# A change to a kernel

A Trainium2 kernel in raw Bass. Each change is traced through the code before it is run; then its result is given, and at the end why.

## The inputs

The reference program's inputs, by name, type and shape:

~~~text
L0_attn_x: float32 [4, 1024, 256]
L0_attn_time_decay: float32 [256]
L0_attn_time_first: float32 [256]
L0_attn_time_shift: float32 [1, 1, 256]
L0_attn_Wk: float32 [256, 256]
L0_attn_Wv: float32 [256, 256]
L0_attn_Wr: float32 [256, 256]
L0_attn_Wck: float32 [1024, 256]
L0_attn_Wcv: float32 [256, 1024]
L0_attn_Wcr: float32 [256, 256]
L0_attn_ln1_w: float32 [256]
L0_attn_ln1_b: float32 [256]
L0_attn_ln2_w: float32 [256]
L0_attn_ln2_b: float32 [256]
L0_ffn_We: float32 [8, 256, 256]
L0_ffn_be: float32 [8, 256]
L0_ffn_Wg: float32 [256, 8]
L0_ffn_bg: float32 [8]
~~~

## The kernel

This version passes the check below. Parts that the changes do not touch are left out, as marked.

~~~python
import concourse.bass as bass
from concourse import mybir
from contextlib import ExitStack
P = 128
B = 4
T = 1024
C = 256
KC = C // P
U = 512
TU = U // P
NU = B * T // U
E = 8
HID = 4 * C
HB = HID // P
Q = E // 2
EPS = 1e-5
KVR0 = 0
WG0 = KVR0 + KC * 3 * C
WE0 = WG0 + KC * E
WCK0 = WE0 + KC * E * C
WCR0 = WCK0 + KC * HID
WCV0 = WCR0 + KC * C
# ... lines 23 to 30 stand in the diff
    ALU, ACT = mybir.AluOpType, mybir.ActivationFunctionType
    x_u = x.rearrange("b (h t p) c -> (b h) p t c", h=T // U, p=P)
    out_u = out.rearrange("b (h t p) c -> (b h) p t c", h=T // U, p=P)
    with ExitStack() as ctx:
        def sb(name, shape, dt=f32):
            return ctx.enter_context(nc.sbuf_tensor(name, shape, dt))
        def sem(name):
            return ctx.enter_context(nc.semaphore(name))
        w_hi, w_lo = sb("w_hi", [P, WCV0], f32r), sb("w_lo", [P, WCV0], f32r)
        wcv_hi, wcv_lo = sb("wcv_hi", [P, WCOLS - WCV0], f32r), sb("wcv_lo", [P, WCOLS - WCV0], f32r)
        keep = sb("keep", [P, 2 * NU * TU * C])
        h2 = keep[:, 0:KC * NU * U].rearrange("p (k n) -> p k n", k=KC)
        z = keep[:, KC * NU * U:].rearrange("p (u n) -> p u n", u=NU)
        raw_a = keep[:, 0:KC * NU * U]
# ... lines 45 to 58 stand in the diff
        nrm2 = sb("nrm2", [P, TU * C])
        xnT_hi, xnT_lo = sb("xnT_hi", [P, KC, U], f32r), sb("xnT_lo", [P, KC, U], f32r)
        h = sb("h", [P, KC, U + 1])
        xx_hi, xx_lo = sb("xx_hi", [P, KC, U], f32r), sb("xx_lo", [P, KC, U], f32r)
        acc = sb("acc", [P, 2, TU * C])
        kg = sb("kg", [P, KC, U])
        vv = sb("vv", [P, KC, U])
        rr = sb("rr", [P, KC, U])
        ep = sb("ep", [P, 2, KC, U])
        sl = sb("sl", [P, KC, U + 1])
        mm = sb("mm", [P, KC, U + 1])
# ... lines 70 to 73 left out
        ve1, r1, nb1 = (sb(n, [P, 2, TU]) for n in ("ve1", "r1", "nb1"))
        half_neg = sb("half_neg", [P, 2, TU])
        ve3, r3, nb3 = (sb(n, [P, TU]) for n in ("ve3", "r3", "nb3"))
        lg, top = sb("lg", [P, TU, E]), sb("top", [P, TU, E])
# ... lines 78 to 89 stand in the diff
        kc_bank, rc_bank = bank[4:6], bank[2:4]
        out_bank = [bank[6:8], bank[0:2]]
        vec_loaded, be_loaded = sem("vec_loaded"), sem("be_loaded")
        w_loaded = [sem(f"w_loaded{i}") for i in range(5)]
        hi_split, lo_split = sem("hi_split"), sem("lo_split")
        ts_ready, consts_ready = sem("ts_ready"), sem("consts_ready")
# ... lines 96 to 117 stand in the diff
        m_ready, ep_clipped, s_ready, d_ready, aa_ready = (sem(n) for n in (
            "m_ready", "ep_clipped", "s_ready", "d_ready", "aa_ready"))
        wkv_own = sem("wkv_own")
        ln1_own, ve1_ready, nb1_ready = sem("ln1_own"), sem("ve1_ready"), sem("nb1_ready")
        h_first = sem("h_first")
        xxx_ready, xx_lo_ready = sem("xxx_ready"), sem("xx_lo_ready")
        g_ready, r1_ready, r3_ready = sem("g_ready"), sem("r1_ready"), sem("r3_ready")
        xn_ready, nrm_ready, z_ready = sem("xn_ready"), sem("nrm_ready"), sem("z_ready")
        a_ready = sem("a_ready")
        ep_own, ts_own = sem("ep_own"), sem("ts_own")
        v_used, y_own, y_ready = sem("v_used"), sem("y_own"), sem("y_ready")
# ... lines 129 to 148 left out
        def from_zero(eng, semaphore, value):
            if not isinstance(value, int) or value > 0:
                eng.wait_ge(semaphore, value)
        def stand_alone(eng, *waits):
            values = [n if isinstance(n, int) else eng.to_reg(n) for _, n in waits]
            eng.wait_ge(vec_loaded, 16)
            for (semaphore, _), n in zip(waits, values):
                from_zero(eng, semaphore, n)
# ... lines 157 to 162 left out
        xxx = nrm[:, :].rearrange("p (k n) -> p k n", k=KC)
        @block.sync
        def _(sp):
            sp.dma_start(xb[:, :].rearrange("p (t c) -> p t c", t=TU), x_u[0]).then_inc(x_loaded, 16)
            sp.dma_start(vec[:, :], vectors).then_inc(vec_loaded, 16)
# ... lines 168 to 174 stand in the diff
                sp.wait_ge(nrm_ready, u)
                sp.dma_start(xb[:, :].rearrange("p (t c) -> p t c", t=TU), x_u[u]).then_inc(x_loaded, 16)
            with sp.Fori(1, NU) as u:
                load_x(u)
            with sp.Fori(0, NU) as u:
                sp.wait_ge(out_ready, 2 * u + 2)
                sp.dma_start(out_u[u], z[:, u, :].rearrange("p (t c) -> p t c", t=TU)).then_inc(stored, 16)
            sp.wait_ge(stored, 16 * NU)
        @block.tensor
        def _(pe):
            mul = nc.tensor.matmul
            def wh(col, n=P):
                return w_hi[:, col:col + n]
            def wl(col, n=P):
                return w_lo[:, col:col + n]
# ... lines 190 to 199 stand in the diff
                    last.then_inc(hT_done, 1)
            def xn_transposes(u):
                pe.wait_ge(xn_ready, u + 1)
                for k in range(KC):
                    pe.wait_ge(kv_read, 4 * u + k + 1)
# ... lines 205 to 208 left out
            def project(u, ps, i):
                for k in range(KC):
                    col = KVR0 + k * 3 * C + i * P
                    mul(ps[:, :], wh(col), xx_hi[:, k, :], start=(k == 0), stop=False)
                    mul(ps[:, :], wh(col), xx_lo[:, k, :], start=False, stop=False)
                    last = mul(ps[:, :], wl(col), xx_hi[:, k, :], start=False, stop=(k == KC - 1))
                return last
            def project_kv(u, i):
# ... lines 217 to 260 stand in the diff
                            last = nc.tensor.transpose(ring[YT_F[i]][:, at:at + P],
                                                       ep[:, 0, k, t * P:(t + 1) * P], ident)
                    last.then_inc(yT_done, 1)
            def h2_transposes(u):
                pe.wait_ge(nrm2_ready, u + 1)
                for k in range(KC):
                    pe.wait_ge(x1_ready, 2 * u + k + 1)
                    for t in range(TU):
# ... lines 269 to 288 stand in the diff
                from_zero(pe, moe_added, 32 * u + max(2 * (f - 2), 0))
                ps = moe_bank[f % 3]
                ts = slice(t * P, (t + 1) * P)
                for k in range(KC):
                    col = WE0 + k * E * C + q * 2 * C
                    mul(ps[:, :], xnT_hi[:, k, ts], wh(col, 2 * C), start=(k == 0), stop=False)
                    mul(ps[:, :], xnT_hi[:, k, ts], wl(col, 2 * C), start=False, stop=False)
                    last = mul(ps[:, :], xnT_lo[:, k, ts], wh(col, 2 * C), start=False, stop=(k == KC - 1))
                last.then_inc(moe_done, 1)
# ... lines 298 to 321 stand in the diff
            for i in range(4):
                project_kv(0, i)
            step(0, first=True)
# ... lines 325 to 330 left out
            def hidden(u, par, j):
# ... lines 332 to 335 left out
                ps = kc_bank[j % 2]
                for k in range(KC):
                    col = WCK0 + k * HID + j * P
# ... lines 339 to 342 left out
            def receptance(u, par, i):
                from_zero(pe, rc_ready, 2 * u + i - 1)
                for t in (2 * i, 2 * i + 1):
                    ps = rc_bank[i][:, (t % 2) * C:(t % 2 + 1) * C]
                    ts = slice(t * P, (t + 1) * P)
                    for k in range(KC):
                        col = WCR0 + k * C
# ... lines 350 to 353 left out
            def values(u, par, j):
# ... lines 355 to 359 left out
                for t in range(TU):
                    ps = out_bank[par][t // 2][:, (t % 2) * C:(t % 2 + 1) * C]
                    ts = slice(t * P, (t + 1) * P)
                    col = slice(j * C, (j + 1) * C)
# ... lines 364 to 387 left out
        def _(act):
            act_fn = nc.scalar.activation
            def split_hi(i):
                act.wait_ge(w_loaded[i], 16)
                for hi, _, src in parts(*CHUNKS[i]):
                    act_fn(hi, src, ACT.Copy).then_inc(hi_split, 1)
            def h_read(u):
                act.wait_ge(h_first, u + 1)
                for k in range(KC):
                    act.wait_ge(hT_done, 2 * u + k + 1)
                    act_fn(h[:, k, 1:U + 1], ring[HT_F[k]][:, :], ACT.Identity,
                           bias=v(V_LN1B, k), scale=v(V_LN1W, k)).then_inc(h_ready, 1)
            def xx_split(u):
                act.wait_ge(xxx_ready, 2 * u + 2)
                from_zero(act, r_done, 2 * u)
                act_fn(xx_hi[:, :, :], xxx, ACT.Copy).then_inc(xx_hi_ready, 1)
            def xn_read(u):
# ... lines 405 to 436 stand in the diff
                act_fn(sl[:, :, 1:U + 1], sl[:, :, 1:U + 1], ACT.Ln).then_inc(ln_ready, 1)
            def exp_d(u):
                act.wait_ge(d_ready, u + 1)
                act_fn(ep[:, 0], kg[:, :, :], ACT.Exp).then_inc(ed_ready, 1)
                act_fn(ep[:, 1], kg[:, :, :], ACT.Exp, scale=-1.0).then_inc(ed_ready, 1)
            def sigmoid_d(u):
                act.wait_ge(aa_ready, 2 * u + 2)
                for k in range(KC):
                    act_fn(ep[:, 1, k, :], kg[:, k, :], ACT.Sigmoid, bias=v(V_U, k)).then_inc(sg_ready, 1)
            def h2_read(u):
                for k in range(KC):
                    act.wait_ge(h2T_done, 2 * u + k + 1)
                    act_fn(h2[:, k, u * U:(u + 1) * U] if isinstance(u, int) else h2[:, k, bass.ds(u * U, U)],
# ... lines 450 to 456 stand in the diff
                                  bias=nb3[:, t:t + 1], scale=r3[:, t:t + 1])
                last.then_inc(nrm2_ready, 1)
            def copy_xn(u):
                stand_alone(act, (xn_ready, u + 1))
                act_fn(z[:, u, :], xn[:, :], ACT.Copy).then_inc(z_copied, 1)
            def keep_x(u, par):
                act.wait_ge(x_loaded, 16 * (u + 1))
                from_zero(act, z_ready, u - 1)
                act_fn(acc[:, par, :], xb[:, :], ACT.Copy).then_inc(x_kept, 1)
# ... lines 466 to 505 stand in the diff
                step(2 * i + 1, 1)
                step(2 * i + 2, 0)
# ... lines 508 to 542 left out
        def _(dve):
            tt, ts_, stt = nc.vector.tensor_tensor, nc.vector.tensor_scalar, nc.vector.scalar_tensor_tensor
            scan = nc.vector.tensor_tensor_scan
            copy = nc.vector.tensor_copy
            def tile(buf, t, n=1):
                return buf[:, t * C:(t + n) * C]
            def split_lo(i):
                dve.wait_ge(hi_split, SPLIT[i])
                for hi, lo, src in parts(*CHUNKS[i]):
                    tt(lo, src, hi, ALU.subtract).then_inc(lo_split, 1)
            def ln1_stats(u):
                dve.wait_ge(x_loaded, 16 * (u + 1))
                for t in range(TU):
                    nc.vector.bn_stats(st1[:, t, :], tile(xb, t)).then_inc(ln1_own, 1)
            def ln1_variances(u):
                stand_alone(dve, (ln1_own, 8 * u + 4))
                for t in range(TU):
                    nc.vector.bn_aggr(mv1[:, t, :], st1[:, t, :]).then_inc(ln1_own, 1)
                dve.wait_ge(ln1_own, 8 * u + 8)
                ts_(ve1[:, 0, :], mv1[:, :, 1], EPS, None, ALU.add).then_inc(ve1_ready, 1)
                ts_(ve1[:, 1, :], mv1[:, :, 1], 1.0 + EPS, EPS * EPS, ALU.mult, ALU.add).then_inc(ve1_ready, 1)
# ... lines 564 to 567 left out
            def h_column(start):
                if start:
                    copy(h[:, :, 0], vec[:, V_TS:V_TS + KC]).then_inc(h_first, 1)
                else:
                    copy(h[:, :, 0], h[:, :, U]).then_inc(h_first, 1)
            def xxx_mix(u, next_starts, last=False):
                for k in range(KC):
                    dve.wait_ge(a_ready, 2 * u + k + 1)
                    stt(xxx[:, k, :], h[:, k, 0:U], tsd[:, 1, k:k + 1], xxx[:, k, :],
                        ALU.mult, ALU.add).then_inc(xxx_ready, 1)
# ... lines 578 to 595 stand in the diff
                dve.wait_ge(gates_own, 13 * u + 4)
                tt(dif[:, :], top[:, :, 0], top[:, :, 1], ALU.subtract).then_inc(dif_ready, 1)
                for t in range(TU):
                    nc.vector.max_index(idx[:, t, :], top[:, t, :], lg[:, t, :]).then_inc(gates_own, 1)
                dve.wait_ge(gates_own, 13 * u + 8)
                copy(idxf[:, :, :], idx[:, :, 0:2]).then_inc(gates_own, 1)
                dve.wait_ge(gates_own, 13 * u + 9)
# ... lines 603 to 625 stand in the diff
                a = tile(acc[:, par], t)
                stt(a, moe_bank[f % 3][:, n * C:(n + 1) * C], gate[:, t, 2 * q + n:2 * q + n + 1], a,
                    ALU.mult, ALU.add).then_inc(moe_added, 1)
            def add_experts(u, par, f):
                add_expert(u, par, f, 0)
                add_expert(u, par, f, 1)
            def add_y(u):
                dve.wait_ge(z_copied, u + 1)
                for i in range(2):
                    dve.wait_ge(yT_done, 2 * u + i + 1)
                    zi = z[:, u, 2 * i * C:2 * (i + 1) * C]
                    tt(zi, zi, ring[YT_F[i]][:, :], ALU.add).then_inc(x1_ready, 1)
            def ln2_stats(u):
# ... lines 639 to 644 stand in the diff
                dve.wait_ge(ln2_own, 8 * u + 8)
                ts_(ve3[:, :], mv2[:, :, 1], EPS, None, ALU.add).then_inc(ve3_ready, 1)
            def ln2_coefficients(u):
                dve.wait_ge(r3_ready, u + 1)
                stt(nb3[:, :], mv2[:, :, 0], -1.0, r3[:, :], ALU.mult, ALU.mult).then_inc(nb3_ready, 1)
            def wkv_max(u, start):
                from_zero(dve, g_ready, u)
                if start:
                    nc.vector.memset(mm[:, :, 0], 0.0).then_inc(wkv_own, 1)
                else:
                    copy(mm[:, :, 0], mm[:, :, U]).then_inc(wkv_own, 1)
                dve.wait_ge(wkv_own, 4 * u + 1)
                for k in range(KC):
                    dve.wait_ge(kv_read, 4 * u + k + 1)
                    scan(mm[:, k, 1:U + 1], kg[:, k, :], zero1[:, 0:1].to_broadcast([P, U]),
                         mm[:, k, 0:1], ALU.max, ALU.max).then_inc(m_ready, 1)
            def wkv_clip(u):
                dve.wait_ge(eg_ready, 2 * u + 2)
                ts_(ep[:, :, :, :], ep[:, :, :, :], 1.0, None, ALU.min).then_inc(ep_clipped, 1)
                dve.wait_ge(ep_clipped, u + 1)
            def wkv_carry(u, start):
                if start:
                    nc.vector.memset(sl[:, :, 0], 0.0).then_inc(wkv_own, 1)
                    nc.vector.memset(s_last[:, :], 1.0).then_inc(wkv_own, 1)
                else:
                    copy(sl[:, :, 0], sl[:, :, U]).then_inc(wkv_own, 2)
            def wkv_sum(u):
                dve.wait_ge(wkv_own, 4 * u + 3)
                for k in range(KC):
                    scan(sl[:, k, 1:U + 1], ep[:, 1, k, :], ep[:, 0, k, :], s_last[:, k:k + 1],
                         ALU.mult, ALU.add).then_inc(m_ready, 1)
                dve.wait_ge(m_ready, 4 * u + 4)
                copy(s_last[:, :], sl[:, :, U]).then_inc(s_ready, 1)
# ... lines 678 to 680 left out
            def wkv_clip_a(u, start):
# ... lines 682 to 686 left out
                else:
                    copy(aa[:, :, 0], aa[:, :, U]).then_inc(wkv_own, 1)
            def wkv_cv(u):
                dve.wait_ge(kv_read, 4 * u + 4)
                stt(ep[:, 0], ep[:, 0], 1.0, vv[:, :, :], ALU.min, ALU.mult).then_inc(ep_own, 1)
            def wkv_aa(u):
                dve.wait_ge(ep_own, 2 * u + 2)
                dve.wait_ge(wkv_own, 4 * u + 4)
                for k in range(KC):
# ... lines 696 to 754 stand in the diff
            ln1_variances(0)
            ts_row = vec[:, V_TS:V_TS + KC]
            ts_(tsd[:, 0, :], ts_row, 1.0, None, ALU.add).then_inc(ts_ready, 1)
            ts_(tsd[:, 1, :], ts_row, -1.0, None, ALU.mult).then_inc(ts_ready, 1)
            ts_(tsd[:, 2, :], ts_row, -1.0, 1.0, ALU.mult, ALU.add).then_inc(ts_ready, 1)
            h_column(True)
            ln1_coefficients(0)
            split_lo(0)
# ... lines 763 to 769 stand in the diff
            step(0, 0, True, first=True)
            with dve.Fori(0, (NU - 4) // 2) as i:
                step(2 * i + 1, 1, False)
                step(2 * i + 2, 0, True)
            step(NU - 3, 1, False)
            step(NU - 2, 0, True, second_last=True)
            step(NU - 1, 1, False, last=True)
            add_y(NU - 1)
            ln2_stats(NU - 1)
            ln2_coefficients(NU - 1)
            x2_hi, x2_lo = (xx_hi, xnT_hi), (xx_lo, xnT_lo)
            def x2_mix(u, half):
                dve.wait_ge(h2_ready, 2 * NU)
                from_zero(dve, x2_hi_ready, u)
                for k in range(KC):
                    ts_(xxx[:, k, :], h2[:, k, bass.ds(u * U, U)], tsd[:, 2, k:k + 1], None,
                        ALU.mult).then_inc(x2_own, 1)
# ... lines 787 to 830 left out
        def _(pool):
            tt, ts_ = nc.gpsimd.tensor_tensor, nc.gpsimd.tensor_scalar
            def tile(buf, t):
                return buf[:, t * C:(t + 1) * C]
# ... lines 835 to 842 left out
            def make_xn(u):
                stand_alone(pool, (xnT_done, 2 * u), (z_copied, u))
                for t in range(TU):
                    last = ts_(tile(xn, t), tile(xb, t), r1[:, 0, t:t + 1], nb1[:, 0, t:t + 1],
                               ALU.mult, ALU.add)
                last.then_inc(xn_ready, 1)
            def scale_h(u):
                for k in range(KC):
                    stand_alone(pool, (h_ready, 2 * u + k + 1), (hT_done, 2 * u + 2))
                    ts_(xxx[:, k, :], h[:, k, 1:U + 1], tsd[:, 0, k:k + 1], 0.0,
                        ALU.mult, ALU.add).then_inc(a_ready, 1)
            def make_g(u):
                pool.wait_ge(m_ready, 4 * u + 2)
# ... lines 856 to 868 stand in the diff
                pool.wait_ge(sg_ready, 2 * u + 2)
                tt(ep[:, 0], ep[:, 0], ep[:, 1], ALU.mult).then_inc(y_own, 1)
                pool.wait_ge(y_own, 2 * u + 1)
                tt(ep[:, 0], ep[:, 0], aa[:, :, 0:U], ALU.add).then_inc(y_own, 1)
# ... lines 873 to 894 stand in the diff
                step(2 * i + 2, 0)
            step(NU - 3, 1)
            step(NU - 2, 0, second_last=True)
# ... lines 898 to 906 left out
def kernel(**inputs):
# ... lines 908 to 917 left out
    kvr = np.concatenate([a["attn_Wk"].T, a["attn_Wv"].T, a["attn_Wr"].T], axis=1)
    we = a["ffn_We"].transpose(1, 0, 2).reshape(C, E * C)
    weights = np.concatenate([rows(w) for w in (
        kvr, a["ffn_Wg"], we, a["attn_Wck"].T, a["attn_Wcr"].T, a["attn_Wcv"].T)], axis=1)
# ... lines 922 to 929 stand in the diff
    nc = bacc.Bacc("TRN2", target_bir_lowering=False, num_devices=1, dynamic_dma_scratch_size=256)
    aps = [nc.dram_tensor(k, val.shape, mb.dt.float32, kind="ExternalInput").ap() for k, val in arrays.items()]
    aps.append(nc.dram_tensor(_OUT[0], _OUT[1], mb.dt.float32, kind="ExternalOutput").ap())
    rwkv_moe(nc, *aps)
    return run_bass_kernel_spmd(nc, [arrays], core_ids=[0]).results[0][_OUT[0]]
~~~

## The check

Each version is built for the chip and then run in the instruction-level simulator with its race detector on. The run must end, and the outputs must be finite and agree with the reference within bounds. A version can fail by a data race, a semaphore race, a deadlock, NaN or inf, wrong values, a read of memory that it has not written, or a refusal by the build. The simulator fills memory that was never written with NaN and refuses most reads of bytes that still belong to an earlier tile. The race detector takes semaphore waits and drains, with what follows from them, as order. Queue order serves between TensorE's matmuls and transposes, except in the row-tile case below; on another engine it does not order a compute instruction's write after an earlier compute instruction's read, whatever the distance. It also counts as data races, when nothing orders them, two engines on one PSUM bank and 32-partition quadrant, reads included; two matmuls from different row tiles of one tiling mode into one bank and quadrant; and two Pool instructions in which different Q7 cores both read or both write the same 16 partitions, the cores being counted from each operand's start partition. A wait on an engine's compute instruction covers its earlier compute instructions. Most reads of SBUF or PSUM bytes last written under another tensor's name are refused, padding included.

## Change 1, to the kernel above

~~~diff
--- before.py
+++ after.py
@@ -23,8 +23,9 @@
 WCOLS = WCV0 + HB * C
 V_LN1W, V_LN1B, V_LN2W, V_LN2B, V_TS, V_U = (KC * i for i in range(6))
 V_BG = 6 * KC
-V_IOTA = V_BG + TU * E
-V_ID = V_IOTA + TU * E
+V_BE_S, V_BE_G, V_GT_S, V_GT_G = (V_BG + 1 + i for i in range(4))
+V_IOTA = V_BG + 5
+V_ID = V_IOTA + E
 VCOLS = V_ID + P
 def rwkv_moe(nc, x, weights, vectors, be, out):
     f32, f32r, u32 = mybir.dt.float32, mybir.dt.float32r, mybir.dt.uint32
@@ -45,14 +46,15 @@
         RAW_A = KC * NU * U
         raw_b = keep[:, 2 * RAW_A - (WCOLS - RAW_A):2 * RAW_A]
         vec = sb("vec", [P, VCOLS])
-        be_sb = sb("be_sb", [E, C])
+        be3 = sb("be3", [3 * E, C], f32r)
+        gate3 = sb("gate3", [P, TU, 3 * E])
+        gate = gate3[:, :, 0:E]
         tsd = sb("tsd", [P, 3, KC])
         zero1 = sb("zero1", [P, 1])
         def v(col, kc=0):
             return vec[:, col + kc:col + kc + 1]
         ident = vec[:, V_ID:V_ID + P]
-        iota = vec[:, V_IOTA:V_IOTA + TU * E].rearrange("p (t e) -> p t e", t=TU)
-        bg = vec[:, V_BG:V_BG + TU * E].rearrange("p (t e) -> p t e", t=TU)
+        iota = vec[:, V_IOTA:V_IOTA + E].unsqueeze(1).to_broadcast([P, TU, E])
         xb = sb("xb", [P, TU * C])
         xn = sb("xn", [P, TU * C])
         nrm = sb("nrm", [P, TU * C])
@@ -78,12 +80,14 @@
         idx = sb("idx", [P, TU, E], u32)
         idxf = sb("idxf", [P, TU, 2])
         dif = sb("dif", [P, TU])
+        ex = sb("ex", [P, TU])
         tw = sb("tw", [P, 2, TU])
         hot = (lg, top)
-        gate = sb("gate", [P, TU, E])
-        gT = mm[0:E, 0, 0:U]
+        lgT = ep[0:E, 1, 0, :]
+        gT3 = xx_lo[0:3 * E, 1, :]
+        be_raw = nrm2[0:3 * E, 0:C]
         bank = [ctx.enter_context(nc.psum_tensor(f"bank{i}", [P, U], f32)) for i in range(8)]
-        XN_F, R_F, HT_F, YT_F, BIAS_F, H2_F, KV_F = (0, 1), (2, 5), (3, 4), (6, 7), (8, 9), (10, 11), range(12, 16)
+        XN_F, R_F, HT_F, YT_F, BIAS_F, H2_F, KV_F = (0, 1), (2, 3), (4, 5), (6, 7), (8, 9), (10, 11), range(12, 16)
         ring = [bank[f % 4] for f in range(16)]
         moe_bank = bank[4:7]
         logit_bank = gT_bank = bank[7]
@@ -96,22 +100,25 @@
         x_loaded = sem("x_loaded")
         hT_done, xnT_done = sem("hT_done"), sem("xnT_done")
         kv_done, r_done = sem("kv_done"), sem("r_done")
-        logits_done, gT_done = sem("logits_done"), sem("gT_done")
+        logits_done, logits_turned, gT_done = (sem(n) for n in (
+            "logits_done", "logits_turned", "gT_done"))
         bias_done = sem("bias_done")
         yT_done, h2T_done = sem("yT_done"), sem("h2T_done")
         moe_done = sem("moe_done")
         xnT_hi_ready, h_ready = sem("xnT_hi_ready"), sem("h_ready")
         kv_read, r_read = sem("kv_read"), sem("r_read")
-        tw_ready, gT_ready = sem("tw_ready"), sem("gT_ready")
+        lgT_ready, ex_ready, gT_ready = sem("lgT_ready"), sem("ex_ready"), sem("gT_ready")
+        be_hi_ready = sem("be_hi_ready")
         eg_ready, ln_ready, ed_ready, sg_ready = (sem(n) for n in (
             "eg_ready", "ln_ready", "ed_ready", "sg_ready"))
         xx_hi_ready = sem("xx_hi_ready")
         h2_ready = sem("h2_ready")
         nrm2_ready, z_copied, x_kept = sem("nrm2_ready"), sem("z_copied"), sem("x_kept")
         xnT_lo_ready = sem("xnT_lo_ready")
-        logits_read, dif_ready, gates_own, gates_ready = (sem(n) for n in (
-            "logits_read", "dif_ready", "gates_own", "gates_ready"))
-        acc_init = sem("acc_init")
+        logits_read, dif_ready, gates_own, gT_split, gates_ready = (sem(n) for n in (
+            "logits_read", "dif_ready", "gates_own", "gT_split", "gates_ready"))
+        tw_own, be_ready = sem("tw_own"), sem("be_ready")
+        acc_biased = sem("acc_biased")
         moe_added = sem("moe_added")
         x1_ready = sem("x1_ready")
         ln2_own, ve3_ready, nb3_ready = sem("ln2_own"), sem("ve3_ready"), sem("nb3_ready")
@@ -168,7 +175,8 @@
             for i, (a, b) in enumerate(CHUNKS):
                 sp.dma_start(raw(a, b), weights[:, a:b]).then_inc(w_loaded[i], 16)
                 if i == 0:
-                    sp.dma_start(be_sb[:, :], be).then_inc(be_loaded, 16)
+                    for n in range(3):
+                        sp.dma_start(be_raw[n * E:(n + 1) * E, :], be).then_inc(be_loaded, 16)
             def load_x(u):
                 sp.wait_ge(x_kept, u)
                 sp.wait_ge(xn_ready, u)
@@ -190,10 +198,7 @@
             def h_transposes(u):
                 pe.wait_ge(nrm_ready, u + 1)
                 for k in range(KC):
-                    if k == 0:
-                        from_zero(pe, kv_read, 4 * u)
-                    else:
-                        from_zero(pe, xnT_lo_ready, 2 * (u - 1) + 1)
+                    from_zero(pe, xnT_lo_ready, 2 * (u - 1) + k + 1)
                     for t in range(TU):
                         last = nc.tensor.transpose(ring[HT_F[k]][:, t * P:(t + 1) * P],
                                                    nrm[:, t * C + k * P:t * C + (k + 1) * P], ident)
@@ -217,44 +222,41 @@
                 if i == 0:
                     pe.wait_ge(xx_lo_ready, u + 1)
                     pe.wait_ge(xx_hi_ready, u + 1)
-                if isinstance(u, int) and u <= 1:
-                    pe.wait_ge(h_ready, 2)
-                    from_zero(pe, r_read, 2 * u)
-                if i < 2:
-                    from_zero(pe, acc_init, 2 * (u - 1) + i + 1)
+                if i < 2 and isinstance(u, int) and u == 0:
+                    pe.wait_ge(h_ready, i + 1)
+                elif i < 2:
+                    pe.wait_ge(acc_biased, 2 * (u - 1) + i + 1)
+                elif isinstance(u, int) and u <= 1:
+                    from_zero(pe, r_read, (i - 1) * u)
                 else:
-                    from_zero(pe, h2_ready, 2 * (u - 2) + i - 1)
+                    pe.wait_ge(h2_ready, 2 * (u - 2) + i - 1)
                 project(u, ring[KV_F[i]], i).then_inc(kv_done, 1)
             def project_r(u, i):
-                if i == 0:
-                    pe.wait_ge(kv_read, 4 * u + 3)
-                else:
-                    pe.wait_ge(xnT_lo_ready, 2 * u + 2)
+                pe.wait_ge(kv_read, 4 * u + 3 + i)
                 project(u, ring[R_F[i]], 4 + i).then_inc(r_done, 1)
             def logits(u):
                 pe.wait_ge(xnT_lo_ready, 2 * u + 2)
                 pe.wait_ge(xnT_hi_ready, 2 * u + 2)
-                from_zero(pe, gT_ready, u)
-                for t in range(TU):
-                    ps = logit_bank[:, t * E:(t + 1) * E]
-                    ts = slice(t * P, (t + 1) * P)
-                    for k in range(KC):
-                        col = WG0 + k * E
-                        mul(ps, xnT_hi[:, k, ts], wh(col, E), start=(k == 0), stop=False)
-                        mul(ps, xnT_hi[:, k, ts], wl(col, E), start=False, stop=False)
-                        last = mul(ps, xnT_lo[:, k, ts], wh(col, E), start=False, stop=(k == KC - 1))
+                from_zero(pe, gT_split, u)
+                for k in range(KC):
+                    col = WG0 + k * E
+                    mul(logit_bank[0:E, :], wh(col, E), xnT_hi[:, k, :], start=(k == 0), stop=False)
+                    mul(logit_bank[0:E, :], wl(col, E), xnT_hi[:, k, :], start=False, stop=False)
+                    last = mul(logit_bank[0:E, :], wh(col, E), xnT_lo[:, k, :], start=False, stop=(k == KC - 1))
                 last.then_inc(logits_done, 1)
+            def logit_transposes(u):
+                pe.wait_ge(lgT_ready, u + 1)
+                for t in range(TU):
+                    last = nc.tensor.transpose(logit_bank[:, t * E:(t + 1) * E],
+                                               lgT[:, t * P:(t + 1) * P], ident[0:E, 0:E])
+                last.then_inc(logits_turned, 1)
             def y_transposes(u):
                 pe.wait_ge(y_ready, u + 1)
                 for i in range(2):
                     if isinstance(u, int) and u == NU - 1:
-                        pe.wait_ge(h2_ready, 2 * u)
-                    elif i == 0:
-                        pe.wait_ge(r_read, 2 * (u + 1) + 1)
-                    elif not (isinstance(u, int) and u == NU - 2):
-                        pe.wait_ge(h_ready, 2 * (u + 2) + 1)
+                        pe.wait_ge(h2_ready, 2 * (u - 1) + i + 1)
                     else:
-                        pe.wait_ge(kv_read, 4 * NU)
+                        pe.wait_ge(r_read, 2 * (u + 1) + i + 1)
                     for t in (2 * i, 2 * i + 1):
                         for k in range(KC):
                             at = (t % 2) * C + k * P
@@ -269,20 +271,19 @@
                         last = nc.tensor.transpose(ring[H2_F[k]][:, t * P:(t + 1) * P],
                                                    nrm2[:, t * C + k * P:t * C + (k + 1) * P], ident)
                     last.then_inc(h2T_done, 1)
+            def gate_transposes(u):
+                pe.wait_ge(gates_ready, u + 1)
+                for t in range(TU):
+                    last = nc.tensor.transpose(gT_bank[0:3 * E, t * P:(t + 1) * P], gate3[:, t, :], ident)
+                last.then_inc(gT_done, 1)
             def gate_bias(u, last=False):
-                pe.wait_ge(gates_ready, u + 1)
-                for t in range(TU):
-                    mm_last = nc.tensor.transpose(gT_bank[0:E, t * P:(t + 1) * P], gate[:, t, :], ident)
-                mm_last.then_inc(gT_done, 1)
-                pe.wait_ge(gT_ready, u + 1)
-                for i in range(2):
-                    if i == 1:
-                        pe.wait_ge(r_read, 2 * u + 2)
-                    elif not last:
-                        pe.wait_ge(h_ready, 2 * (u + 1) + 2)
-                    for t in (2 * i, 2 * i + 1):
+                pe.wait_ge(gT_split, u + 1)
+                for i, tiles in enumerate(((2, 3), (0, 1))):
+                    if not last:
+                        pe.wait_ge(h_ready, 2 * (u + 1) + i + 1)
+                    for t in tiles:
                         mm_last = mul(ring[BIAS_F[i]][:, (t % 2) * C:(t % 2 + 1) * C],
-                                   gT[:, t * P:(t + 1) * P], be_sb[:, :], start=True, stop=True)
+                                      gT3[:, t * P:(t + 1) * P], be3[:, :], start=True, stop=True)
                     mm_last.then_inc(bias_done, 1)
             def experts(u, f):
                 t, q = f // Q, f % Q
@@ -298,24 +299,29 @@
             def step(u, first=False, last=False):
                 xn_transposes(u)
                 project_r(u, 0)
+                project_r(u, 1)
+                logits(u)
                 if not last:
                     h_transposes(u + 1)
-                logits(u)
-                project_r(u, 1)
                 if not first:
                     y_transposes(u - 1)
-                gate_bias(u, last)
                 if first:
                     pe.wait_ge(hi_split, SPLIT[2])
                     pe.wait_ge(lo_split, SPLIT[2])
+                    pe.wait_ge(be_ready, 1)
                 for f in range(TU * Q):
                     if f in (9, 11, 13, 15) and not last:
                         project_kv(u + 1, (f - 9) // 2)
                     experts(u, f)
-                    if f == 4 and not first:
+                    if f == 0:
+                        logit_transposes(u)
+                    if f == 2:
+                        gate_transposes(u)
+                    if f == 3:
+                        gate_bias(u, last)
+                    if f == 8 and not first:
                         h2_transposes(u - 1)
             pe.wait_ge(vec_loaded, 16)
-            pe.wait_ge(be_loaded, 16)
             h_transposes(0)
             pe.wait_ge(hi_split, SPLIT[0])
             pe.wait_ge(lo_split, SPLIT[0])
@@ -405,32 +411,34 @@
                 for k in range(KC):
                     act.wait_ge(xnT_done, 2 * u + k + 1)
                     act_fn(xnT_hi[:, k, :], ring[XN_F[k]][:, :], ACT.Copy).then_inc(xnT_hi_ready, 1)
-            def kv_out(u):
-                for i in range(4):
-                    act.wait_ge(kv_done, 4 * u + i + 1)
-                    if i == 0:
-                        from_zero(act, sg_ready, 2 * u)
-                    if i == 2:
-                        from_zero(act, v_used, u)
-                    act_fn((kg, vv)[i // 2][:, i % 2, :], ring[KV_F[i]][:, :],
-                           ACT.Copy).then_inc(kv_read, 1)
+            def kv_out(u, i):
+                act.wait_ge(kv_done, 4 * u + i + 1)
+                if i == 0:
+                    from_zero(act, sg_ready, 2 * u)
+                if i == 2:
+                    from_zero(act, v_used, u)
+                act_fn((kg, vv)[i // 2][:, i % 2, :], ring[KV_F[i]][:, :], ACT.Copy).then_inc(kv_read, 1)
             def r_out(u, i):
                 act.wait_ge(r_done, 2 * u + i + 1)
                 from_zero(act, y_ready, u)
                 act_fn(rr[:, i, :], ring[R_F[i]][:, :], ACT.Sigmoid).then_inc(r_read, 1)
-            def top_weights(u):
+            def lgT_read(u):
+                act.wait_ge(logits_done, u + 1)
+                from_zero(act, y_ready, u)
+                act_fn(lgT, logit_bank[0:E, :], ACT.Identity, bias=vec[0:E, V_BG:V_BG + 1]).then_inc(lgT_ready, 1)
+            def top_exp(u):
                 act.wait_ge(dif_ready, u + 1)
-                act_fn(tw[:, 0, :], dif[:, :], ACT.Sigmoid).then_inc(tw_ready, 1)
-                act_fn(tw[:, 1, :], dif[:, :], ACT.Sigmoid, scale=-1.0).then_inc(tw_ready, 1)
+                act_fn(ex[:, :], dif[:, :], ACT.Exp, scale=-1.0).then_inc(ex_ready, 1)
             def gT_read(u):
                 act.wait_ge(gT_done, u + 1)
-                act.wait_ge(g_ready, u + 1)
-                act_fn(gT, gT_bank[0:E, :], ACT.Copy).then_inc(gT_ready, 1)
+                act.wait_ge(r_done, 2 * u + 2)
+                act_fn(gT3, gT_bank[0:3 * E, :], ACT.Identity, bias=0.0,
+                       scale=vec[0:3 * E, V_GT_G:V_GT_G + 1]).then_inc(gT_ready, 1)
             def exp_g(u):
-                nc.scalar.preload_act_table_set("natural_log_exp_and_others")
                 act.wait_ge(g_ready, u + 1)
                 from_zero(act, yT_done, 2 * u)
                 act_fn(ep[:, 0], kg[:, :, :], ACT.Exp).then_inc(eg_ready, 1)
+                act.wait_ge(logits_turned, u + 1)
                 act_fn(ep[:, 1], kg[:, :, :], ACT.Exp, scale=-1.0).then_inc(eg_ready, 1)
             def ln_s(u):
                 act.wait_ge(s_ready, u + 1)
@@ -450,7 +458,6 @@
                            ring[H2_F[k]][:, :], ACT.Identity,
                            bias=v(V_LN2B, k), scale=v(V_LN2W, k)).then_inc(h2_ready, 1)
             def ln2_norm(u):
-                from_zero(act, h2T_done, 2 * u)
                 stand_alone(act, (nb3_ready, u + 1))
                 for t in range(TU):
                     last = act_fn(nrm2[:, t * C:(t + 1) * C], z[:, u, t * C:(t + 1) * C], ACT.Identity,
@@ -466,40 +473,47 @@
             def step(u, par, first=False, last=False):
                 xn_read(u)
                 r_out(u, 0)
+                r_out(u, 1)
+                nc.scalar.preload_act_table_set("natural_log_exp_and_others")
+                lgT_read(u)
                 if not last:
                     h_read(u + 1)
-                top_weights(u)
-                r_out(u, 1)
-                gT_read(u)
                 if first:
-                    split_hi(1)
                     split_hi(2)
                 exp_g(u)
+                top_exp(u)
+                gT_read(u)
                 if not last:
                     xx_split(u + 1)
                 if first:
                     split_hi(3)
                     split_hi(4)
+                ln_s(u)
                 if not first:
                     ln2_norm(u - 1)
-                ln_s(u)
                 if not last:
                     copy_xn(u + 1)
+                exp_d(u)
+                if not last:
+                    keep_x(u + 1, 1 - par)
                 if not first:
                     h2_read(u - 1)
-                exp_d(u)
-                if not last:
-                    keep_x(u + 1, 1 - par)
                 sigmoid_d(u)
                 if not last:
-                    kv_out(u + 1)
+                    for i in range(4):
+                        kv_out(u + 1, i)
             act.wait_ge(vec_loaded, 16)
             keep_x(0, 0)
             split_hi(0)
             h_read(0)
             xx_split(0)
+            split_hi(1)
+            act.wait_ge(be_loaded, 3 * 16)
+            act_fn(be3[:, :], be_raw, ACT.Identity, bias=0.0,
+                   scale=vec[0:3 * E, V_BE_G:V_BE_G + 1]).then_inc(be_hi_ready, 1)
             copy_xn(0)
-            kv_out(0)
+            for i in range(4):
+                kv_out(0, i)
             step(0, 0, first=True)
             act.wait_ge(lo_split, SPLIT[4])
             with act.Fori(0, (NU - 2) // 2) as i:
@@ -578,18 +592,15 @@
                 if not last:
                     dve.wait_ge(xxx_ready, 2 * u + 2)
                     h_column(next_starts)
-            def xx_low(u):
-                dve.wait_ge(xx_hi_ready, u + 1)
-                tt(xx_lo[:, :, :], xxx, xx_hi[:, :, :], ALU.subtract).then_inc(xx_lo_ready, 1)
             def xn_low(u):
                 for k in range(KC):
                     dve.wait_ge(xnT_hi_ready, 2 * u + k + 1)
                     tt(xnT_lo[:, k, :], ring[XN_F[k]][:, :], xnT_hi[:, k, :],
                        ALU.subtract).then_inc(xnT_lo_ready, 1)
-            def gates(u):
-                dve.wait_ge(logits_done, u + 1)
-                tt(lg[:, :, :], logit_bank[:, 0:TU * E].rearrange("p (t e) -> p t e", t=TU), bg,
-                   ALU.add).then_inc(logits_read, 1)
+            def choose_experts(u):
+                dve.wait_ge(logits_turned, u + 1)
+                copy(lg[:, :, :], logit_bank[:, 0:TU * E].rearrange("p (t e) -> p t e", t=TU)).then_inc(
+                    logits_read, 1)
                 stand_alone(dve, (logits_read, u + 1))
                 for t in range(TU):
                     nc.vector.max(top[:, t, :], lg[:, t, :]).then_inc(gates_own, 1)
@@ -603,23 +614,40 @@
                 for n in range(2):
                     tt(hot[n][:, :, :], iota, idxf[:, :, n:n + 1].to_broadcast([P, TU, E]),
                        ALU.is_equal).then_inc(gates_own, 1)
+            def weigh_experts(u):
+                dve.wait_ge(ex_ready, u + 1)
+                ts_(tw[:, 0, :], ex[:, :], 1.0, None, ALU.add).then_inc(tw_own, 1)
+                dve.wait_ge(tw_own, 3 * u + 1)
+                nc.vector.reciprocal(tw[:, 0, :], tw[:, 0, :]).then_inc(tw_own, 1)
+                dve.wait_ge(tw_own, 3 * u + 2)
+                tt(tw[:, 1, :], ex[:, :], tw[:, 0, :], ALU.mult).then_inc(tw_own, 1)
+                dve.wait_ge(tw_own, 3 * u + 3)
                 dve.wait_ge(gates_own, 13 * u + 11)
-                dve.wait_ge(tw_ready, 2 * u + 2)
                 for n in range(2):
                     tt(hot[n][:, :, :], hot[n][:, :, :], tw[:, n, :].unsqueeze(2).to_broadcast([P, TU, E]),
                        ALU.mult).then_inc(gates_own, 1)
                 dve.wait_ge(gates_own, 13 * u + 13)
-                tt(gate[:, :, :], hot[0][:, :, :], hot[1][:, :, :], ALU.add).then_inc(gates_ready, 1)
-            def start_acc(u, par):
+                from_zero(dve, gT_done, u)
+                tt(gate3[:, :, :].rearrange("p t (s e) -> p t s e", s=3),
+                   hot[0][:, :, :].unsqueeze(2).to_broadcast([P, TU, 3, E]),
+                   hot[1][:, :, :].unsqueeze(2).to_broadcast([P, TU, 3, E]), ALU.add).then_inc(gates_ready, 1)
+            def split_gates(u):
+                dve.wait_ge(gT_ready, u + 1)
+                stt(gT3, gT_bank[0:3 * E, :], vec[0:3 * E, V_GT_S:V_GT_S + 1], gT3,
+                    ALU.mult, ALU.add).then_inc(gT_split, 1)
+            def add_bias(u, par, i):
+                dve.wait_ge(bias_done, 2 * u + i + 1)
                 dve.wait_ge(x_kept, u + 1)
-                for i in range(2):
-                    dve.wait_ge(bias_done, 2 * u + i + 1)
-                    a = tile(acc[:, par], 2 * i, 2)
-                    tt(a, a, ring[BIAS_F[i]][:, :], ALU.add).then_inc(acc_init, 1)
+                if i == 1:
+                    dve.wait_ge(moe_added, 32 * u + 16)
+                a = acc[:, par, 2 * (1 - i) * C:2 * (2 - i) * C]
+                tt(a, a, ring[BIAS_F[i]][:, :], ALU.add).then_inc(acc_biased, 1)
             def add_expert(u, par, f, n):
                 t, q = f // Q, f % Q
                 if f == 0 and n == 0:
-                    dve.wait_ge(acc_init, 2 * u + 2)
+                    dve.wait_ge(x_kept, u + 1)
+                if f == TU * Q // 2 and n == 0:
+                    dve.wait_ge(acc_biased, 2 * u + 1)
                 if n == 0:
                     dve.wait_ge(moe_done, TU * Q * u + f + 1)
                 dve.wait_ge(moe_added, 32 * u + 2 * f + n)
@@ -639,6 +667,7 @@
                 stand_alone(dve, (x1_ready, 2 * u + 2))
                 for t in range(TU):
                     nc.vector.bn_stats(st2[:, t, :], z[:, u, t * C:(t + 1) * C]).then_inc(ln2_own, 1)
+            def ln2_variances(u):
                 stand_alone(dve, (ln2_own, 8 * u + 4))
                 for t in range(TU):
                     nc.vector.bn_aggr(mv2[:, t, :], st2[:, t, :]).then_inc(ln2_own, 1)
@@ -696,59 +725,75 @@
                     scan(aa[:, k, 1:U + 1], ep[:, 1, k, :], ep[:, 0, k, :], aa[:, k, 0:1],
                          ALU.mult, ALU.add).then_inc(aa_ready, 1)
             def step(u, par, start, first=False, last=False, second_last=False):
-                wkv_max(u, start)
                 xn_low(u)
-                gates(u)
+                wkv_carry(u, start)
                 if first:
                     split_lo(1)
+                    split_lo(2)
+                    dve.wait_ge(be_hi_ready, 1)
+                    stt(be3[:, :], be_raw, vec[0:3 * E, V_BE_S:V_BE_S + 1], be3[:, :],
+                        ALU.mult, ALU.add).then_inc(be_ready, 1)
                 else:
                     add_y(u - 1)
-                if not last:
-                    xxx_mix(u + 1, next_starts=start, last=second_last)
+                choose_experts(u)
                 if not first:
                     ln2_stats(u - 1)
-                if first:
-                    split_lo(2)
-                start_acc(u, par)
+                weigh_experts(u)
+                dve.wait_ge(gates_ready, u + 1)
                 add_expert(u, par, 0, 0)
-                wkv_carry(u, start)
-                wkv_clip(u)
                 add_expert(u, par, 0, 1)
                 if not first:
+                    ln2_variances(u - 1)
+                add_expert(u, par, 1, 0)
+                split_gates(u)
+                add_expert(u, par, 1, 1)
+                wkv_clip(u)
+                if not last:
+                    xxx_mix(u + 1, next_starts=start, last=second_last)
+                add_expert(u, par, 2, 0)
+                wkv_sum(u)
+                add_expert(u, par, 2, 1)
+                if not first:
                     ln2_coefficients(u - 1)
-                if not last:
-                    xx_low(u + 1)
-                add_expert(u, par, 1, 0)
-                wkv_sum(u)
-                add_expert(u, par, 1, 1)
-                add_experts(u, par, 2)
                 add_experts(u, par, 3)
+                add_expert(u, par, 4, 0)
+                add_bias(u, par, 0)
+                add_expert(u, par, 4, 1)
+                add_expert(u, par, 5, 0)
                 wkv_d(u)
-                add_experts(u, par, 4)
-                add_expert(u, par, 5, 0)
+                add_expert(u, par, 5, 1)
+                add_experts(u, par, 6)
+                add_expert(u, par, 7, 0)
                 wkv_clip_a(u, start)
-                add_expert(u, par, 5, 1)
+                add_expert(u, par, 7, 1)
                 wkv_cv(u)
-                add_experts(u, par, 6)
+                add_expert(u, par, 8, 0)
                 wkv_aa(u)
-                for f in (7, 8, 9, 10, 11):
-                    add_experts(u, par, f)
+                add_expert(u, par, 8, 1)
+                add_expert(u, par, 9, 0)
+                add_bias(u, par, 1)
+                add_expert(u, par, 9, 1)
+                add_experts(u, par, 10)
                 if first:
                     split_lo(3)
                     split_lo(4)
+                add_expert(u, par, 11, 0)
+                if not last and not second_last:
+                    ln1_stats(u + 2)
+                add_expert(u, par, 11, 1)
                 add_expert(u, par, 12, 0)
                 if not last and not second_last:
-                    ln1_stats(u + 2)
+                    ln1_variances(u + 2)
                 add_expert(u, par, 12, 1)
                 add_expert(u, par, 13, 0)
-                if not last and not second_last:
-                    ln1_variances(u + 2)
+                if not last:
+                    wkv_max(u + 1, not start and not first)
                 add_expert(u, par, 13, 1)
-                add_experts(u, par, 14)
-                add_expert(u, par, 15, 0)
+                add_expert(u, par, 14, 0)
                 if not last and not second_last:
                     ln1_coefficients(u + 2)
-                add_expert(u, par, 15, 1)
+                add_expert(u, par, 14, 1)
+                add_experts(u, par, 15)
             nc.vector.memset(zero1[:, :], 0.0).then_inc(ts_own, 1)
             nc.vector.memset(half_neg[:, :, :], -0.5).then_inc(consts_ready, 1)
             ln1_stats(0)
@@ -763,7 +808,7 @@
             dve.wait_ge(ts_ready, 3)
             dve.wait_ge(ts_own, 1)
             xxx_mix(0, next_starts=False)
-            xx_low(0)
+            wkv_max(0, True)
             ln1_stats(1)
             ln1_variances(1)
             ln1_coefficients(1)
@@ -856,13 +901,16 @@
                 tt(kg[:, :, :], kg[:, :, :], mm[:, :, 0:U], ALU.subtract).then_inc(g_ready, 1)
             def ln2_rstd(u):
                 pool.wait_ge(ve3_ready, u + 1)
-                from_zero(pool, nrm2_ready, u)
                 tt(r3[:, :], ve3[:, :], half_neg[:, 0, :], ALU.pow).then_inc(r3_ready, 1)
             def add_acc(u, par):
                 pool.wait_ge(nrm2_ready, u + 1)
                 pool.wait_ge(moe_added, 32 * (u + 1))
                 tt(z[:, u, :], z[:, u, :], acc[:, par, :], ALU.add).then_inc(z_ready, 1)
-            def finish_wkv(u):
+            def xx_low(u):
+                pool.wait_ge(xx_hi_ready, u + 1)
+                from_zero(pool, bias_done, 2 * u)
+                tt(xx_lo[:, :, :], xxx, xx_hi[:, :, :], ALU.subtract).then_inc(xx_lo_ready, 1)
+            def finish_wkv(u, between=None):
                 pool.wait_ge(aa_ready, 2 * u + 2)
                 tt(ep[:, 0], vv[:, :, :], aa[:, :, 0:U], ALU.subtract).then_inc(v_used, 1)
                 pool.wait_ge(v_used, u + 1)
@@ -873,22 +921,28 @@
                 pool.wait_ge(y_own, 2 * u + 2)
                 tt(ep[:, 0], ep[:, 0], rr[:, :, :], ALU.mult).then_inc(y_ready, 1)
             def step(u, par, first=False, last=False, second_last=False):
-                make_g(u)
-                if not last:
+                if not last:
+                    make_xn(u + 1)
                     scale_h(u + 1)
-                    make_xn(u + 1)
                 if not first:
                     ln2_rstd(u - 1)
+                if not last:
+                    xx_low(u + 1)
+                if not first:
                     add_acc(u - 1, 1 - par)
                 finish_wkv(u)
                 if not last and not second_last:
                     ln1_norm(u + 2)
+                if not last:
+                    make_g(u + 1)
             pool.wait_ge(consts_ready, 1)
             ln1_norm(0)
             make_xn(0)
             pool.wait_ge(ts_ready, 3)
             scale_h(0)
+            xx_low(0)
             ln1_norm(1)
+            make_g(0)
             step(0, 0, first=True)
             with pool.Fori(0, (NU - 4) // 2) as i:
                 step(2 * i + 1, 1)
@@ -922,8 +976,9 @@
     vectors = np.concatenate(
         [column(a["attn_" + n]) for n in ("ln1_w", "ln1_b", "ln2_w", "ln2_b")]
         + [column(a["attn_time_shift"]), column(a["attn_time_first"]),
-           np.broadcast_to(np.tile(a["ffn_bg"], TU), (P, TU * E)),
-           np.broadcast_to(np.tile(np.arange(E, dtype=np.float32), TU), (P, TU * E)),
+           np.pad(a["ffn_bg"].reshape(E, 1), ((0, P - E), (0, 0))),
+           np.repeat(np.float32([[0, 1, 0, 1], [0, 1, 1, -1], [1, -1, 0, 1], [0, 0, 0, 0]]), (E, E, E, P - 3 * E), axis=0),
+           np.broadcast_to(np.arange(E, dtype=np.float32), (P, E)),
            np.eye(P, dtype=np.float32)], axis=1)
     arrays = {"x": a["attn_x"], "weights": weights, "vectors": vectors, "be": a["ffn_be"]}
     arrays = {k: np.ascontiguousarray(val) for k, val in arrays.items()}
~~~

### Trace

1. The diff, hunk by hunk.
 - Vector columns: `V_BG`=12, four scale columns at 13 to 16, `V_IOTA`=17, `V_ID`=25.
 - `be3` and `gate3` replace `be_sb` and `gate`. `iota` becomes a broadcast.
 - `lgT` lies in `ep[0:8,1,0,:]`, `gT3` in `xx_lo[0:24,1,:]`, and `be_raw` in `nrm2`.
 - Ring: `R_F` becomes (2,3) and `HT_F` (4,5).
 - Semaphores are replaced: `acc_init` by `acc_biased`, `gT_ready` gains `gT_split`, and `tw_own` and `be_ready` are new.
 - SP: three `be` DMAs.
 - PE: ring waits, transposed logits, `gate_transposes`, a reordered `step`.
 - ACT: `lgT_read`, `top_exp`, a `gT3` write, the `be3` write, and one wait dropped from `ln2_norm`.
 - DVE: `gates` is split into `choose_experts` and `weigh_experts`; `add_bias` and `split_gates` are added; `ln2_variances` is cut out of `ln2_stats`; `wkv_max` moves one step earlier.
 - Pool: `xx_low` arrives, and `make_g` moves one step earlier.
 - Host: the `vectors` layout.

2. Do the host columns match? One bias column, four scales, 8 iota and 128 identity columns follow 12, giving 13, 17 and 25. Column by column, the scales are BE_S=(0,0,1), BE_G=(1,1,-1), GT_S=(0,1,0), GT_G=(1,-1,1). `be3` becomes hi, hi, be-hi. `gT3` becomes hi, g-hi, hi. The 24-row product is hi·hi + lo·hi + hi·lo, so the split is sound.

3. Ring banks. XN, HT and BIAS use banks 0,1; R, YT and H2 use 2,3; KV uses 0 to 3.
 - `h_transposes(u+1)` waits `xnT_lo_ready` 2u+k+1, and DVE's `xn_low` itself waited for ACT's read, so both readers are done.
 - BIAS waits `h_ready` 2(u+1)+i+1. In the last step `logits` has already waited `xnT_lo_ready` 2u+2.
 - KV(u+1) with i<2 waits `acc_biased` 2u+i+1. With i≥2 it waits `h2_ready` 2(u-1)+i-1. For KV(1) it waits `r_read` 1 and 2 instead.
 - YT(u-1) waits `r_read` 2u+i+1, and H2 waits `x1_ready`.
 - Each bank's previous reader is covered.

4. Bank 7. `logits(u)` waits `gT_split` u. Its transposes wait `lgT_ready`, after ACT has read. `gate_transposes` waits `gates_ready`, which follows the DVE copy. `split_gates` waits `gT_ready`, so ACT and DVE do not read together. The PSUM page of the Trainium skill requires ordering per bank and quadrant, and these waits give it.

5. Aliases.
 - `lgT`: `from_zero(act, y_ready, u)` clears Pool's previous use, and the second exponential waits `logits_turned`.
 - `gT3`: ACT waits `r_done` 2u+2 before writing. Pool's `xx_low(u+1)` waits `bias_done` 2u+2 before overwriting.
 - `be_raw`: the first `ln2_norm(0)` waits `nb3_ready` 1, which DVE posts after its `be3` read. `be_loaded` is awaited at 48, the full count of three DMAs.

6. `ln2_norm` lost `h2T_done`. Does it overwrite `nrm2` under PE's read? `h2_read(u-2)` in ACT's preceding step waits `h2T_done` for both k before `ln2_norm(u-1)`. That closes the suspicion.

7. `xx_low` is now on Pool, and `ln1_norm` writes the same bytes as `xxx`. In a step, `finish_wkv` lies between and `pool.wait_ge(v_used, u + 1)` covers the earlier Pool read. Before `step(0)`, `ln1_norm(1)` follows `xx_low(0)` directly. Its body and that of `ln1_coefficients` are left out, so which wait guards that one case cannot be read here.

8. Gate arithmetic. `gates_own` goes 4, 8, 9, 11, 13 per u, matching its waits. `tw_own` goes 3u+1, 3u+2, 3u+3, each awaited. With e=exp(-dif), the weights are 1/(1+e) and e/(1+e). The broadcast add has three free dimensions on each operand, which fits three 3-D patterns.

9. Early `wkv_max`. The prelude raises `wkv_own` to 1 and `m_ready` to 2. Step 0 then takes `wkv_own` to 3 and 4 and `m_ready` to 4. `wkv_max(1, False)` follows with waits `g_ready` 1 and `wkv_own` 5. Step 2i+1 passes True, since the next u is even. The counts stay monotonic.

10. Does a middle step run through?
 - PE issues experts 0 to 2 after `moe_added` 32u, with the logit transposes after f=0 and the gate transposes after f=2.
 - DVE reaches `split_gates` after the add of (1,0). ACT's `gT_read` needs only `gT_done`.
 - `gate_bias` after f=3 needs `gT_split` and `h_ready`, both met.
 - KV(u+1) at f=9 needs `acc_biased` 2u+1, given after the add of (4,0). At f=11 it needs 2u+2, given after (9,0), whose expert was issued earlier.
 - `nrm2_ready` for H2 at f=8 needs `nb3_ready`, given after the add of (2,1).
 - No cycle appears in the steady state.

11. Now the removed part of `ln2_stats`. Before, one function ran `bn_stats`, `bn_aggr`, the wait on `ln2_own` 8u+8, and `ts_(ve3[:, :], ...).then_inc(ve3_ready, 1)`. The line `def ln2_variances(u):` is inserted after the `bn_stats` loop, so `bn_aggr` and the `ve3` write belong to the new function. Who calls it? `step` does, with `ln2_variances(u - 1)` when not first. For steps 1 to 7 that covers u=0 to 6, leaving `ve3_ready` at 7 (NU=8).

12. Is u=7 served by the tail? After `step(NU - 1, 1, False, last=True)` the printed lines are `add_y(NU - 1)`, `ln2_stats(NU - 1)`, `ln2_coefficients(NU - 1)`, directly followed by `x2_hi, x2_lo = ...`. They lie outside every hunk: the neighbouring hunk ends before `step(0, 0, True, first=True)`. So `ln2_stats(7)` raises `ln2_own` only by its four `bn_stats`, to 60. Nothing runs `bn_aggr` for u=7 and `ve3_ready` stays at 7.

13. What then waits? DVE's `ln2_coefficients(7)` executes `dve.wait_ge(r3_ready, 8)`. `r3_ready` is raised by Pool's `ln2_rstd(u)`, after `pool.wait_ge(ve3_ready, u + 1)`. Steps call it for u up to 6, giving 7. A call for u=7 would need `ve3_ready` 8, which never comes. DVE stops there, so `nb3_ready` 8 is never posted, and ACT's normalisation of unit 7, its `h2` columns and DVE's second phase (`dve.wait_ge(h2_ready, 2 * NU)`) cannot proceed. Pool's tail being left out does not alter this: with or without a call for u=7, no printed line can raise `r3_ready` to 8.

14. Weighing. The main loop's banks, aliases and counts close on the printed lines, apart from the unseen bodies of step 7. The missing `ln2_variances(NU - 1)` is certain on every schedule and leaves DVE waiting for ever after the last expert step. The forecast is a deadlock.

Verdict before the run: it deadlocks (chance of passing: 3 in 100).

### Result

The version deadlocked.

~~~text
DeadlockException: Deadlock detected!
simulate(): machine quiescent with 25 timeline(s) still parked — deadlock:
  core 0 I-2119: parked on SemWait { wait: SyncWait { sync_type: semaphore, id: 153, ant_name: Some("nb3_ready"), wait_mode: sem_ge_imm, wait_value: Some(8), wait_reg: None }, receive_overhead_ns: 8 }
  core 0 I-4180: parked on SemWait { wait: SyncWait { sync_type: semaphore, id: 168, ant_name: Some("r3_ready"), wait_mode: sem_ge_imm, wait_value: Some(8), wait_reg: None }, receive_overhead_ns: 7 }
[cut]
~~~

## Trying a fix

Steps 12 and 13 found this fault. The printed, cut message shows `r3_ready` awaited at 8 in I-4180, matching `ln2_coefficients(NU - 1)`, and `nb3_ready` at 8 in I-2119, matching `ln2_norm`. The repair must supply the tail's missing `ln2_variances(NU - 1)`, between its statistics and coefficients.

~~~diff
--- before.py
+++ after.py
@@ -822,4 +822,5 @@
             add_y(NU - 1)
             ln2_stats(NU - 1)
+            ln2_variances(NU - 1)
             ln2_coefficients(NU - 1)
             x2_hi, x2_lo = (xx_hi, xnT_hi), (xx_lo, xnT_lo)
~~~

The call takes `ln2_own` from 60 to 64 and `ve3_ready` to 8, so Pool can raise `r3_ready` to 8 and the parked chain moves. `ln2_coefficients(6)` already waited for Pool's read of the old `ve3`, and the wait on `ln2_own` 60 covers the old reads of `mv2`. No buffer is added. The remaining risk is a second fault in the final phase, whose bodies are mostly left out, or wrong values that the deadlock hid. The chance is good. Chance of passing: 86 in 100.

The patched version passed the check.

The run confirms the cause and the whole patched version under the simulator and its race detector; it was not run on a chip. The added call cures the fault: unit 7 gets its `bn_aggr` and its `ve3` write. It keeps every part of the change, including the split inside `step`, and adds no further wait to the loop. The tail is the one printed call of `ln2_stats` without its partner, so no other place needs mending.

## Why change 1 failed

The rule that decides comes from the code: a wait for 8 on a semaphore raised once per unit needs all eight units' increments, so a part split off a function must be called wherever the whole was. `step` serves units 0 to 6, and only the tail serves unit 7. Before the change the undivided `ln2_stats` protected that tail.

A chip would be harmed too (not run): no instruction raises `ve3_ready` to 8, so Pool's increment of `r3_ready` to 8 cannot happen, and the Trainium skill's page "Debugging Trainium Hangs" names unsatisfiable semaphore waits as a cause of kernel hangs.

The trace in hindsight. The forecast was right. Steps 11 to 13 decided it: the split, the unaltered tail, and the count that stays one short. The 60 for `ln2_own` recounts as 7·8 + 4.

Step 10 is false where it says "ACT's `gT_read` needs only `gT_done`": the code also has `act.wait_ge(r_done, 2 * u + 2)`, as step 5 notes, and `exp_g` and `top_exp` with their own waits stand ahead of it on ACT. Those waits are met, so its conclusion stands.

Step 7's `ln1_norm` doubt rests on left-out lines, as does step 9's fourth `wkv_own` increment in the start branch. The patched version passed with both parts unaltered, so neither was a fault under the check, although which left-out wait guards `ln1_norm(1)` still cannot be read here.

To carry over. When a function is split so that part of its body, with a semaphore increment, moves into a new one, list every call of the old function, those after the main loop included, and recount the increments against the last unit's wait.
